# A change to a kernel

A Trainium2 kernel in raw Bass. Each change is traced through the code before it is run; then its result is given, and at the end why.

## The inputs

From the reference program:

~~~python
kernel_name = 'mk_conv_preact_d2_conv_nchw384_r4_25cd39'
_drawn_inputs = setup_inputs
def setup_inputs(seed: int=0):
    np.random.seed(seed)
    _w = jnp.asarray
    def _rec_inputs():
        import jax
        import jax.numpy as jnp
        _gk = jax.random.key(seed)
        x = -0.0002221 + 1 * jax.random.normal(jax.random.fold_in(_gk, 1), (16, 96, 16, 16), jnp.float32)
        return x
    x = _rec_inputs()
    def _L0_conv_setup():
        import jax, jax.numpy as jnp
        import numpy as np
        from jax import lax
        NUM_HEADS = 8
        EPS = 1e-12
        def _l2norm(t):
            n = jnp.sqrt(jnp.sum(t * t, axis=-1, keepdims=True))
            return t / jnp.maximum(n, EPS)
        key = jax.random.key(seed)
        k1, k2, k3, k4 = jax.random.split(key, 4)
        b, c, h, w = (16, 96, 16, 16)
        x = jax.random.normal(k1, (b, c, h, w), dtype=jnp.float32)
        w_qkv = jax.random.normal(k2, (3 * c, c), dtype=jnp.float32) * (1.0 / np.sqrt(c))
        w_dw = jax.random.normal(k3, (3 * c, 1, 3, 3), dtype=jnp.float32) * (1.0 / 3.0)
        w_proj = jax.random.normal(k4, (c, c), dtype=jnp.float32) * (1.0 / np.sqrt(c))
        temperature = jnp.ones((1, NUM_HEADS, 1, 1), dtype=jnp.float32)
        return {'x': x, 'w_qkv': w_qkv, 'w_dw': w_dw, 'w_proj': w_proj, 'temperature': temperature}
    _L0_conv_all = _L0_conv_setup()
    _L0_conv_in = {k: v for k, v in _L0_conv_all.items() if k in ('w_qkv', 'w_dw', 'w_proj', 'temperature')}
    del _L0_conv_all
    def _L1_conv_setup():
        import jax, jax.numpy as jnp
        import numpy as np
        B, C, H, W = (32, 96, 28, 28)
        E, HID, K = (4, 96, 2)
        key = jax.random.key(seed)
        ks = jax.random.split(key, 5)
        x = jax.random.normal(ks[0], (B, C, H, W), jnp.float32)
        gate_w = jax.random.normal(ks[1], (C, E), jnp.float32) * 0.02
        gate_b = jnp.zeros((E,), jnp.float32)
        w1 = jax.random.normal(ks[2], (E, HID, C), jnp.float32) * 0.02
        b1 = jnp.zeros((E, HID), jnp.float32)
        w2 = jax.random.normal(ks[3], (E, C, HID), jnp.float32) * 0.02
        b2 = jnp.zeros((E, C), jnp.float32)
        return {'x': x, 'gate_w': gate_w, 'gate_b': gate_b, 'w1': w1, 'b1': b1, 'w2': w2, 'b2': b2}
    _L1_conv_all = _L1_conv_setup()
    _L1_conv_in = {k: v for k, v in _L1_conv_all.items() if k in ('gate_w', 'gate_b', 'w1', 'b1', 'w2', 'b2')}
    del _L1_conv_all
    return {'x': x, 'L0_conv_w_qkv': _L0_conv_in['w_qkv'], 'L0_conv_w_dw': _L0_conv_in['w_dw'], 'L0_conv_w_proj': _L0_conv_in['w_proj'], 'L0_conv_temperature': _L0_conv_in['temperature'], 'L1_conv_gate_w': _L1_conv_in['gate_w'], 'L1_conv_gate_b': _L1_conv_in['gate_b'], 'L1_conv_w1': _L1_conv_in['w1'], 'L1_conv_b1': _L1_conv_in['b1'], 'L1_conv_w2': _L1_conv_in['w2'], 'L1_conv_b2': _L1_conv_in['b2']}
def setup_inputs(seed=0):
    import zlib
    import numpy as np
    out = dict(_drawn_inputs(seed))
    spreads = {'L0_conv_temperature': (1.0, 0.6),
     'L1_conv_gate_b': (0.0, 0.8),
     'L1_conv_b1': (0.0, 0.335),
     'L1_conv_b2': (0.0, 0.1)}
    factors = {'L1_conv_gate_w': 8.0}
    for name, (base, spread) in spreads.items():
        noise = np.random.default_rng([zlib.crc32(name.encode()), seed]).standard_normal(out[name].shape)
        drawn = base * np.exp(spread * noise) if base else spread * noise
        out[name] = jnp.asarray(drawn.astype(out[name].dtype))
    for name, factor in factors.items():
        out[name] = (out[name] * factor).astype(out[name].dtype)
    return out
~~~

## The kernel

This version passes the check below. Parts that the changes do not touch are left out, as marked.

~~~python
from contextlib import ExitStack
import concourse.bass as bass
from concourse import mybir
ALU = mybir.AluOpType
ACT = mybir.ActivationFunctionType
AX = mybir.AxisListType
F32 = mybir.dt.float32
F16 = mybir.dt.float16
BF16 = mybir.dt.bfloat16
B, C, H, W = 16, 96, 16, 16
HW = H * W
PAIRS = B // 2
T = 2 * HW
TILES = T // 128
TAPS = 9
HEADS = 8
D = C // HEADS
GROUP = C // 32
EXPERTS = 4
ED = EXPERTS * C
MT = ED // 128
QK = 2 * C
GN_EPS = 1e-5
L2_EPS = 1e-12
X_SCALE = 16.0
W_SCALE = 16.0
TINY = 1e-20
URANK = 6
U = 2 * URANK
VP = W + 2
VLEN = H * VP
PACKS = 6
NT = PAIRS * TILES
EARLY = 4 * TILES
HT = PAIRS * MT
CHAIN_COLS = [(0, 2), (2, 6), (6, 10), (10, 16), (16, 20), (20, 24), (24, 28), (28, 30), (30, 32)]
TURN_CHAIN = {0: 1, 1: 2, 3: 3, 4: 4, 6: 5}
X_CHAIN = [0, 1, 1, 2, 2, 3, 3, 3]
Y_CHAIN = [4, 4, 5, 5, 6, 6, 7, 8]
STATS_BEFORE = [1, 3, 5, 9, 10, 12, 14, 15, 16]
RELU_DVE = (2, 14, 17)
CONSTS = [("ident", 128), ("avg", C), ("dev", C), ("head", C), ("slot", D), ("tri", 16),
          ("sel", 2), ("part", 3)]
CONST_AT = {}
# ... lines 45 to 48 left out
CONST_W = _at
def build(nc, x, w_qkv, w_dw, w_proj, temperature, gate_w, gate_b, w1, b1, w2, b2, consts, out):
    ctx = ExitStack()
    with ctx:
        def sb(name, shape, dt=F32):
            return ctx.enter_context(nc.sbuf_tensor(name, shape, dt))
        def sem(name):
            return ctx.enter_context(nc.semaphore(name))
        cst = sb("cst", [128, CONST_W])
        def const(name, parts):
            a, b = CONST_AT[name]
            return cst[0:parts, a:b]
# ... lines 61 to 102 left out
        mv = sb("mv", [C, 32, 2])
        dev2 = sb("dev2", [C, 32])
        var_dev = sb("var_dev", [C, 32])
        var_eps = sb("var_eps", [C, 32])
        rstd = sb("rstd", [C, 32])
        shift = sb("shift", [C, 32])
# ... lines 109 to 146 left out
        beaten = sb("beaten", [128, NT, 16])
        rank = sb("rank", [128, NT, EXPERTS])
        chosen = sb("chosen", [128, 2, NT, EXPERTS])
        present = sb("present", [128, 3, 2, EXPERTS])
        top_all = sb("top_all", [128, 2, NT, EXPERTS])
        top = sb("top", [128, 2, NT])
        top_diff = sb("top_diff", [128, NT])
        top_exp = sb("top_exp", [128, NT])
# ... lines 155 to 180 left out
        def ps(name, width=512):
            return ctx.enter_context(nc.psum_tensor(name, [128, width], F32))
        qk_ps = [ps("qk_ps0"), ps("qk_ps1")]
        v_ps = ps("v_ps", 1024)
        sc_ps = ps("sc_ps")
        small_ps = ps("small_ps")
# ... lines 187 to 190 left out
        coef_ps = hid_ps[0:3]
        y_ps = [mix_ps[:, :], v_bank[1]]
        uT_bank = [sc_ps, out_ps, sc_ps, out_ps]
        MEAN, DEVI, VAR = 0, 32, 64
        SQ, RK = QK, QK + 4
        COUNT, BIAS = 0, 64
        def logit_ps(p):
# ... lines 198 to 223 left out
        dev_ready = sem("dev_ready")
# ... lines 225 to 227 left out
        rstd_ready = sem("rstd_ready")
        norm_done = sem("norm_done")
# ... lines 230 to 250 left out
        rk_taken = sem("rk_taken")
# ... lines 252 to 264 left out
        logit_free = sem("logit_free")
# ... lines 266 to 273 left out
        top_exp_ready = sem("top_exp_ready")
        present_ready = sem("present_ready")
# ... lines 276 to 282 left out
        u_ready = sem("u_ready")
        uT_done = sem("uT_done")
        u_taken = sem("u_taken")
# ... lines 286 to 291 left out
        out_dram = out.rearrange("(i b) c h w -> i c b (h w)", b=2)
        def wait(eng, s, value):
            if value > 0:
                eng.wait_ge(s, value)
        def chunk(c):
            return slice(0, EARLY) if c == 0 else slice(EARLY, NT)
        def pair_packed(i):
            return 16 * PACKS * (i // 2 if i % 2 == 0 else (i + 1) // 2)
        def inner(t, dx):
            return t[0:C, dx, :, 1:H + 1, :]
# ... lines 302 to 307 left out
        def by_dve(h):
            return sum(1 for n in RELU_DVE if n <= h)
# ... lines 310 to 314 left out
        def gate_beaten(eng, c):
            t = chunk(c)
            eng.wait_ge(compared, 3 * c + 1)
            eng.tensor_tensor(tied[:, t, :], ties[:, t, :],
                              const("tri", 128).unsqueeze(1).broadcast_to([128, t.stop - t.start, 16]), ALU.mult)\
               .then_inc(compared, 1)
            eng.wait_ge(compared, 3 * c + 2)
            eng.tensor_tensor(beaten[:, t, :], tied[:, t, :],
                              beats[:, t, :, :].rearrange("p t e j -> p t (e j)"), ALU.add).then_inc(compared, 1)
# ... lines 324 to 375 left out
        def _(eng):
# ... lines 377 to 395 left out
            def take_qk(i, b):
                eng.wait_ge(tile_done, TILES * i + 2 * b + 2)
                wait(eng, gram_done, i)
                src = qk_ps[b][:, 0:2 * QK].rearrange("p (t o) -> p t o", t=2)
                eng.copy(qk_sb[:, 2 * b:2 * b + 2, :], src)
                eng.activation(qk_sq[:, 2 * b:2 * b + 2, :], src, ACT.Square).then_inc(qk_taken, 1)
            def square_dev(k):
                lo, hi = CHAIN_COLS[k]
                eng.wait_ge(mean_ready, k + 1)
                eng.activation(dev2[:, lo:hi], small_ps[0:C, DEVI + lo:DEVI + hi], ACT.Square).then_inc(dev_ready, 1)
            def normalise(i):
                p = i % 2
                eng.wait_ge(norm_done, X_CHAIN[i] + 1)
                wait(eng, lo_mid, i - 1)
                for b in range(2):
                    a = eng.activation(xs[p][:, b * HW:(b + 1) * HW], x_sb[:, i, b * HW:(b + 1) * HW], ACT.Identity,
# ... lines 412 to 430 left out
            def heads_exp(a):
                eng.wait_ge(max_ready, a + 1)
                for b in range(2):
                    e = eng.activation(sc_exp[:, b, :], sc_qk[:, b, :], ACT.Exp, bias=neg_max[:, b:b + 1],
                                       accum_out=sc_sum[:, b:b + 1])
                e.then_inc(exp_ready, 1)
            def take_mix(a):
                eng.wait_ge(mix_done, a + 1)
                wait(eng, out_done, a)
                eng.copy(mix_sb[:, :, :], mix_ps[0:C, 0:QK].rearrange("p (b o) -> p b o", b=2)).then_inc(mix_ready, 1)
            def normalise2(i):
                at = 16 + 2 * i
                eng.wait_ge(norm_done, Y_CHAIN[i] + 1)
                wait(eng, gate_done, i - 3)
                wait(eng, xn2_lo_ready, i - 3)
                for b in range(2):
                    a = eng.activation(xn2[i % 4][:, b * HW:(b + 1) * HW], x_sb[:, i, b * HW:(b + 1) * HW],
                                       ACT.Identity, scale=rstd[:, at + b:at + b + 1], bias=shift[:, at + b:at + b + 1])
                a.then_inc(xn2_ready, 1)
                eng.wait_ge(xn2_ready, i + 1)
                eng.copy(xn2_hi[:, i, :], xn2[i % 4][:, :]).then_inc(xn2_hi_ready, 1)
            def relu(h):
                m, n = h // MT, h % MT
                eng.wait_ge(hid_done, h + 1)
                eng.activation(hidden[:, m, n, :], hid_ps[h % 4], ACT.Relu, bias=b1_scaled[:, n:n + 1])\
                   .then_inc(hid_by_act, 1)
            def gate_exps(c):
                eng.wait_ge(g_in_ready, c + 1)
                eng.activation(g_exp[:, chunk(c), :], g_in[:, chunk(c), :], ACT.Exp).then_inc(g_exp_ready, 1)
            def top_exps(c):
                eng.wait_ge(top_diff_ready, c + 1)
                eng.activation(top_exp[:, chunk(c)], top_diff[:, chunk(c)], ACT.Exp).then_inc(top_exp_ready, 1)
            def take_u(n):
                eng.wait_ge(uT_done, n + 1)
                eng.copy(u_sb[:, n * 1024:(n + 1) * 1024],
                         uT_bank[n][0:U, :].bitcast(BF16)[:, 0:1024]).then_inc(u_taken, 1)
            square_dev(0)
            normalise(0)
# ... lines 469 to 473 left out
            for i in range(PAIRS):
# ... lines 475 to 488 left out
                take_qk(i, 0)
                if i >= 5:
                    normalise2(i - 5)
                if i == 0:
                    copy_late()
                if i == PAIRS - 1:
                    normalise2(3)
                if i >= 1:
                    heads_exp(i - 1)
            take_qk(7, 1)
            take_mix(6)
            relu(0)
            square_dev(6)
            relu(1)
            relu(3)
            normalise2(4)
            heads_exp(7)
            square_dev(7)
            relu(4)
            take_mix(7)
            relu(5)
            relu(6)
            gate_exps(0)
            relu(7)
            normalise2(5)
            square_dev(8)
            relu(8)
            normalise2(6)
            relu(9)
            relu(10)
            relu(11)
            normalise2(7)
            top_exps(0)
            relu(12)
            relu(13)
            gate_exps(1)
            relu(15)
            relu(16)
            take_u(0)
            for h in range(18, HT):
                relu(h)
            eng.wait_ge(bias_done, 1)
            eng.copy(bias32[:, :], small_ps[0:U, BIAS:BIAS + C]).then_inc(bias_copied, 1)
            take_u(1)
            top_exps(1)
            take_u(2)
            take_u(3)
        @block.gpsimd
        def _(eng):
# ... lines 538 to 552 left out
            def low_xn2(i):
                eng.wait_ge(xn2_hi_ready, i + 1)
                eng.tensor_tensor(xn2_lo[:, i, :], xn2[i % 4][:, :], xn2_hi[:, i, :], ALU.subtract)\
                   .then_inc(xn2_lo_ready, 1)
            def sum_squares(a):
                sq = qk_sq[:, :, :].rearrange("p (b h) o -> p b h o", b=2)
                eng.wait_ge(qk_taken, 2 * a + 2)
                eng.tensor_tensor(sq_sum[:, :, :], sq[:, :, 0, :], sq[:, :, 1, :], ALU.add).then_inc(sq_ready, 1)
            def head_rnorm(a):
                eng.wait_ge(norm2_ready, a + 1)
                eng.tensor_tensor(rnorm[:, :], norm2[:, :], minus_half[:, 0:4], ALU.pow).then_inc(rnorm_ready, 1)
            def root(k):
                lo, hi = CHAIN_COLS[k]
                eng.wait_ge(eps_ready, k + 1)
                eng.tensor_tensor(rstd[:, lo:hi], var_eps[:, lo:hi], minus_half[:, 0:hi - lo], ALU.pow)\
                   .then_inc(rstd_ready, 1)
# ... lines 569 to 579 left out
                    root(TURN_CHAIN[i])
                if i >= 5:
                    low_xn2(i - 5)
            sum_squares(7)
            head_rnorm(7)
            root(6)
            low_xn2(3)
            root(7)
            low_xn2(4)
            gate_beaten(eng, 0)
            root(8)
            low_xn2(5)
            low_xn2(6)
            low_xn2(7)
            steps = [0]
            def step(ins):
                steps[0] += 1
                ins.then_inc(bias_step, 1)
                eng.wait_ge(bias_step, steps[0])
# ... lines 599 to 611 left out
        def _(eng):
# ... lines 613 to 626 left out
            def conv_taps(i, n, first, last):
# ... lines 628 to 659 left out
                if last == TAPS:
                    mm.then_inc(tile_done, 1)
            def keep_warm(n, to=qk_ps[1]):
                for _ in range(n):
                    eng.matmul(to[:, 0:128], ones[:, :], ones[:, :], start=True, stop=True)
            def norm_means(k, gates):
                lo, hi = CHAIN_COLS[k]
                eng.wait_ge(mv_ready, k + 1)
                wait(eng, norm_done, k)
                wait(eng, logit_free, gates)
                if k == 0:
                    eng.wait_ge(in_c, 16)
                eng.matmul(small_ps[0:C, MEAN + lo:MEAN + hi], const("avg", C), mv[:, lo:hi, 0], start=True, stop=True)
                eng.matmul(small_ps[0:C, DEVI + lo:DEVI + hi], const("dev", C), mv[:, lo:hi, 0], start=True, stop=True)\
                   .then_inc(mean_ready, 1)
            def norm_vars(k):
                lo, hi = CHAIN_COLS[k]
                eng.wait_ge(vd_ready, k + 1)
                eng.matmul(small_ps[0:C, VAR + lo:VAR + hi], const("avg", C), var_dev[:, lo:hi], start=True, stop=True)\
                   .then_inc(var_ready, 1)
            def project_v(i):
                p = i % 2
                eng.wait_ge(hi_mid, i + 1)
                eng.wait_ge(lo_mid, i + 1)
                wait(eng, tap_done, 8 * i)
                if i == 0:
                    eng.wait_ge(wv_set, 2)
                    eng.wait_ge(v_zero, 1)
                for b in range(2):
                    to = v_bank[b][0:C, VP:VP + VLEN].rearrange("c (h w) -> c h w", w=VP)[:, :, 2:VP]
                    for n, (wt, xt) in enumerate(((wv_hi, x_a), (wv_lo, x_a), (wv_hi, x_lo))):
                        mm = eng.matmul(to, wt[:, :], inner(xt[p], 1)[:, b], start=(n == 0), stop=(n == 2))
                mm.then_inc(v_ready, 1)
            def gram(a):
                eng.wait_ge(qk_taken, 2 * a + 2)
                wait(eng, rk_taken, a)
                for b in range(2):
                    for h in range(2):
                        eng.matmul(sc_ps[0:C, b * C:(b + 1) * C], qk_sb[:, 2 * b + h, 0:C],
                                   qk_sb[:, 2 * b + h, C:QK], start=(h == 0), stop=(h == 1))
            def norms(a):
                eng.wait_ge(sq_ready, a + 1)
                if a == 0:
                    eng.wait_ge(ones_set, 2)
                for b in range(2):
                    for kind in range(2):
                        at = SQ + 2 * kind + b
                        mm = eng.matmul(sc_ps[0:C, at:at + 1], sq_sum[:, b, kind * C:(kind + 1) * C],
                                        ones[:, 0:1], start=True, stop=True)
                mm.then_inc(gram_done, 1)
            def spread_rk(a):
                eng.wait_ge(diag_ready, a + 1)
                eng.matmul(sc_ps[0:C, RK:RK + 2 * D], const("head", C), k_diag[:, :, :].rearrange("p b e -> p (b e)"),
                           start=True, stop=True).then_inc(rk_done, 1)
            def mix_heads(a):
                eng.wait_ge(attn_ready, a + 1)
                if a == 0:
                    eng.wait_ge(late_set, 2)
                    eng.wait_ge(w1_lo_set, 1)
                for b in range(2):
                    mm = eng.matmul(mix_ps[0:C, b * C:(b + 1) * C], attn[:, b, :], wprojT[:, :], start=True, stop=True)
                mm.then_inc(mix_done, 1)
            def apply_mix(a):
                eng.wait_ge(mix_ready, a + 1)
                eng.wait_ge(tap_done, 8 * (a + 1))
                wait(eng, x1_done, a)
                for b in range(2):
                    mm = eng.matmul(out_ps[0:C, b * HW:(b + 1) * HW], mix_sb[:, b, :],
                                    v_acc[a % 3][:, b, :].rearrange("c (h w) -> c h w", w=VP)[:, :, 0:W],
                                    start=True, stop=True)
                mm.then_inc(out_done, 1)
            def gate(p, chains, mixes):
                eng.wait_ge(xn2_ready, p + 1)
                wait(eng, logit_free, p)
                if p < 3:
                    eng.wait_ge(norm_done, chains)
                else:
                    eng.wait_ge(mix_ready, mixes)
                for t in range(TILES):
                    mm = eng.matmul(logit_ps(p)[:, 4 * t:4 * t + 4], xn2[p % 4][:, t * 128:(t + 1) * 128],
                                    gate_w_sb[:, :], start=True, stop=True)
                mm.then_inc(gate_done, 1)
            def first(h):
                m, n = h // MT, h % MT
                if h >= 4:
                    wait_hidden_taken(eng, h - 4)
                elif h < 2:
                    eng.wait_ge(qk_taken, 2 * PAIRS - 1 + h)
                else:
                    eng.wait_ge(tap_done, 8 * PAIRS)
                if n == 0:
                    eng.wait_ge(xn2_lo_ready, m + 1)
                to = hid_ps[h % 4]
                eng.matmul(to, w1_hi[:, n, :], xn2_hi[:, m, :], start=True, stop=False)
                eng.matmul(to, w1_lo[:, n, :], xn2_hi[:, m, :], start=False, stop=False)
                eng.matmul(to, w1_hi[:, n, :], xn2_lo[:, m, :], start=False, stop=True).then_inc(hid_done, 1)
# ... lines 756 to 762 left out
            for i in range(PAIRS):
# ... lines 764 to 786 left out
                if i == 0:
                    prepare_late()
                if i >= 5:
                    gate(i - 5, {5: 5, 6: 6, 7: 6}[i], 0)
                if i + 1 < PAIRS:
                    project_v(i + 1)
            first(0)
            mix_heads(6)
            gram(7)
            norm_means(6, 3)
            first(1)
            norms(7)
            apply_mix(6)
            norm_vars(6)
            first(2)
            first(3)
            spread_rk(7)
            first(4)
            norm_means(7, 3)
            first(5)
            mix_heads(7)
            norm_vars(7)
            first(6)
            apply_mix(7)
            gate(3, 0, 8)
            first(7)
            gate(4, 0, 8)
            first(8)
            norm_means(8, 3)
            gate(5, 0, 8)
            first(9)
            norm_vars(8)
            first(10)
            gate(6, 0, 8)
            first(11)
            first(12)
            first(13)
            gate(7, 0, 8)
            first(14)
            def turn_u(n):
                for s in range(8):
                    mm = eng.transpose(uT_bank[n][0:U, :].bitcast(BF16)[:, s * 128:(s + 1) * 128],
                                       u_tok[:, 8 * n + s, :], ident_bf[:, :])
                mm.then_inc(uT_done, 1)
            eng.wait_ge(u_ready, 1)
            eng.wait_ge(rk_taken, PAIRS)
            eng.wait_ge(x1_done, PAIRS)
            turn_u(0)
            turn_u(1)
            for h in (15, 16, 17, 18):
                first(h)
            eng.wait_ge(present_ready, 1)
            eng.wait_ge(norm_done, 9)
            both = present[:, 2, :, :]
            eng.matmul(small_ps[0:U, COUNT:COUNT + 2 * EXPERTS], ones[:, 0:U], both.rearrange("p r e -> p (r e)"),
                       start=True, stop=True)
            for r in range(2):
# ... lines 844 to 886 left out
            eng.wait_ge(spread_ready, 1)
            eng.wait_ge(u_taken, 1)
            for m in range(MT):
                coef(0, m)
            keep_warm(3, mix_ps[:, 256:512])
            eng.wait_ge(u_taken, 2)
            second(0)
            second(1)
            eng.wait_ge(u_ready, 2)
            turn_u(2)
            turn_u(3)
            second(2)
            eng.wait_ge(u_taken, 4)
            for i in range(3, PAIRS - 1):
                second(i)
            last_second(PAIRS - 1)
        @block.vector
        def _(eng):
# ... lines 905 to 990 left out
            def x_stats(i):
                eng.wait_ge(in_x[i], 16)
                image_stats(i, 2 * i)
            def x1_stats(i):
                eng.wait_ge(x1_done, i + 1)
                image_stats(i, 16 + 2 * i)
            def channel_means(k):
                eng.wait_ge(stats_done, STATS_BEFORE[k])
                for at in range(*CHAIN_COLS[k]):
                    s = eng.bn_aggr(mv[:, at, :], stats[:, at, :])
                s.then_inc(mv_ready, 1)
            def add_dev(k):
                lo, hi = CHAIN_COLS[k]
                eng.wait_ge(mv_ready, k + 1)
                eng.wait_ge(dev_ready, k + 1)
                eng.tensor_tensor(var_dev[:, lo:hi], mv[:, lo:hi, 1], dev2[:, lo:hi], ALU.add).then_inc(vd_ready, 1)
            def add_eps(k):
                lo, hi = CHAIN_COLS[k]
                eng.wait_ge(var_ready, k + 1)
                eng.tensor_scalar(var_eps[:, lo:hi], small_ps[0:C, VAR + lo:VAR + hi], GN_EPS, X_SCALE ** -2,
                                  ALU.add, ALU.mult).then_inc(eps_ready, 1)
            def make_shift(k):
                lo, hi = CHAIN_COLS[k]
                eng.wait_ge(rstd_ready, k + 1)
                eng.scalar_tensor_tensor(out=shift[:, lo:hi], in0=small_ps[0:C, MEAN + lo:MEAN + hi], scalar=-1.0,
                                         in1=rstd[:, lo:hi], op0=ALU.mult, op1=ALU.mult).then_inc(norm_done, 1)
            OUTER = [(dy, dx) for dy in (-1, 0, 1) for dx in (-1, 0, 1) if (dy, dx) != (0, 0)]
            def taps(i, lo, hi):
                if lo == 0:
                    eng.wait_ge(v_init, i + 1)
# ... lines 1021 to 1026 left out
            def add_mix(a):
                eng.wait_ge(out_done, a + 1)
                eng.tensor_tensor(x_sb[:, a, :], x_sb[:, a, :], out_ps[0:C, :], ALU.add).then_inc(x1_done, 1)
# ... lines 1030 to 1040 left out
            def head_factors(a):
                eng.wait_ge(rnorm_ready, a + 1)
                eng.tensor_tensor(k_diag[:, :, :], const("slot", C).unsqueeze(1).broadcast_to([C, 2, D]),
                                  rnorm[:, 2:4].unsqueeze(2).broadcast_to([C, 2, D]), ALU.mult)\
                   .then_inc(diag_ready, 1)
                eng.tensor_scalar(q_fac[:, :], rnorm[:, 0:2], temp_sb[:, 0:1], None, ALU.mult).then_inc(qfac_set, 1)
            def head_max(a):
                eng.wait_ge(rk_done, a + 1)
                eng.wait_ge(picked_set, a + 1)
                eng.tensor_tensor(sc_k[:, :, :], picked[:, :, :],
                                  sc_ps[0:C, RK:RK + 2 * D].rearrange("p (b e) -> p b e", b=2), ALU.mult)\
                   .then_inc(rk_taken, 1)
                eng.wait_ge(rk_taken, a + 1)
                eng.wait_ge(qfac_set, a + 1)
                wait(eng, exp_ready, a)
                eng.tensor_tensor(sc_qk[:, :, :], sc_k[:, :, :], q_fac[:, :].unsqueeze(2).broadcast_to([C, 2, D]),
                                  ALU.mult).then_inc(score_set, 1)
                eng.wait_ge(score_set, a + 1)
                eng.tensor_reduce(neg_max[:, :], sc_qk[:, :, :], AX.X, ALU.max, negate=True).then_inc(max_ready, 1)
            def head_attn(a):
                eng.wait_ge(exp_ready, a + 1)
                eng.reciprocal(sc_rec[:, :], sc_sum[:, :]).then_inc(rec_set, 1)
                eng.wait_ge(rec_set, a + 1)
                wait(eng, mix_done, a)
                for b in range(2):
                    s = eng.scalar_tensor_tensor(out=attn[:, b, :].rearrange("p (h e) -> p h e", h=HEADS),
                                                 in0=sc_exp[:, b, :].unsqueeze(1).broadcast_to([C, HEADS, D]),
                                                 scalar=sc_rec[:, b:b + 1],
                                                 in1=const("head", C).rearrange("p (h e) -> p h e", h=HEADS),
                                                 op0=ALU.mult, op1=ALU.mult)
                s.then_inc(attn_ready, 1)
            def take_logits(p):
                eng.wait_ge(gate_done, p + 1)
                eng.scalar_tensor_tensor(
                    out=logits[:, p, :, :], in0=logit_ps(p).rearrange("p (t e) -> p t e", t=TILES),
                    scalar=1.0 / X_SCALE, in1=gate_b_sb[:, :].unsqueeze(1).broadcast_to([128, TILES, EXPERTS]),
                    op0=ALU.mult, op1=ALU.add).then_inc(logit_free, 1)
            def relu(h):
                m, n = h // MT, h % MT
                eng.wait_ge(hid_done, h + 1)
                eng.tensor_scalar(hidden[:, m, n, :], hid_ps[h % 4], b1_scaled[:, n:n + 1], 0.0, ALU.add, ALU.max)\
                   .then_inc(hid_by_dve, 1)
            steps = [0]
            def step(ins):
                steps[0] += 1
                ins.then_inc(g_step, 1)
                eng.wait_ge(g_step, steps[0])
            def gate_logits(c):
                t = chunk(c)
                flat = logits[:, :, :, :].rearrange("p i t e -> p (i t) e")[:, t, :]
                eng.wait_ge(logit_free, EARLY // TILES if c == 0 else PAIRS)
                step(eng.tensor_reduce(g_max[:, t], flat, AX.X, ALU.max))
                eng.tensor_tensor(g_in[:, t, :], flat, g_max[:, t].unsqueeze(2).broadcast_to(list(flat.shape)),
                                  ALU.subtract).then_inc(g_in_ready, 1)
            def gate_compare(c):
                t = chunk(c)
                every = [128, t.stop - t.start, EXPERTS, EXPERTS]
                score_j = g_exp[:, t, :].unsqueeze(2).broadcast_to(every)
                score_e = g_exp[:, t, :].unsqueeze(3).broadcast_to(every)
                eng.wait_ge(g_exp_ready, c + 1)
                eng.tensor_tensor(beats[:, t, :, :], score_j, score_e, ALU.is_gt)
                eng.tensor_tensor(ties[:, t, :].rearrange("p t (e j) -> p t e j", e=EXPERTS), score_j, score_e,
                                  ALU.is_equal).then_inc(compared, 1)
            def gate_rank(c):
                t = chunk(c)
                eng.wait_ge(compared, 3 * c + 3)
                step(eng.tensor_reduce(rank[:, t, :], beaten[:, t, :].rearrange("p t (e j) -> p t e j", e=EXPERTS),
                                       AX.X, ALU.add))
            def gate_present(c):
                t = chunk(c)
                eng.tensor_scalar(chosen[:, 0, t, :], rank[:, t, :], 0.0, None, ALU.is_equal)
                step(eng.tensor_scalar(chosen[:, 1, t, :], rank[:, t, :], 1.0, None, ALU.is_equal))
                step(eng.tensor_reduce(present[:, c, :, :], chosen[:, :, t, :].rearrange("p r t e -> p r e t"),
                                       AX.X, ALU.max))
                if c == 1:
                    eng.tensor_tensor(present[:, 2, :, :], present[:, 0, :, :], present[:, 1, :, :], ALU.max)\
                       .then_inc(present_ready, 1)
            def gate_scores(c):
                t = chunk(c)
                n = t.stop - t.start
                step(eng.tensor_reduce(g_sum[:, t], g_exp[:, t, :], AX.X, ALU.add))
                step(eng.reciprocal(g_rec[:, t], g_sum[:, t]))
                step(eng.tensor_tensor(g_prob[:, t, :], g_exp[:, t, :],
                                       g_rec[:, t].unsqueeze(2).broadcast_to([128, n, EXPERTS]), ALU.mult))
                step(eng.tensor_tensor(top_all[:, :, t, :], chosen[:, :, t, :],
                                       g_prob[:, t, :].unsqueeze(1).broadcast_to([128, 2, n, EXPERTS]), ALU.mult))
                step(eng.tensor_reduce(top[:, :, t], top_all[:, :, t, :], AX.X, ALU.add))
                eng.tensor_tensor(top_diff[:, t], top[:, 1, t], top[:, 0, t], ALU.subtract).then_inc(top_diff_ready, 1)
            def gate_weights(c):
                t = chunk(c)
                eng.wait_ge(top_exp_ready, c + 1)
                step(eng.tensor_scalar(top_den[:, t], top_exp[:, t], 1.0, None, ALU.add))
                step(eng.reciprocal(top_w[:, 0, t], top_den[:, t]))
                step(eng.tensor_tensor(top_w[:, 1, t], top_exp[:, t], top_w[:, 0, t], ALU.mult))
            def gate_parts(c):
                t = chunk(c)
                n = t.stop - t.start
                step(eng.tensor_copy(tw_hi[:, :, t], top_w[:, :, t]))
                step(eng.tensor_tensor(tw_rest[:, :, t], top_w[:, :, t], tw_hi[:, :, t], ALU.subtract))
                step(eng.tensor_copy(tw_mid[:, :, t], tw_rest[:, :, t]))
                step(eng.tensor_tensor(tw_lo[:, :, t], tw_rest[:, :, t], tw_mid[:, :, t], ALU.subtract))
                for part, at, k in ((tw_hi, 0, 3), (tw_mid, 3, 2), (tw_lo, 5, 1)):
                    s = eng.tensor_copy(
                        u_tok[:, t, :].rearrange("p t (r u) -> p r t u", r=2)[:, :, :, at:at + k],
                        part[:, :, t].unsqueeze(3).broadcast_to([128, 2, n, k]))
                s.then_inc(u_ready, 1)
# ... lines 1147 to 1172 left out
            for i in range(1, PAIRS):
# ... lines 1174 to 1189 left out
                head_max(i - 1)
                if i >= 2:
                    add_mix(i - 2)
                    x1_stats(i - 2)
                head_attn(i - 1)
                if i == 1:
                    x_stats(5)
                if i == 2:
# ... lines 1198 to 1200 left out
                    channel_means(TURN_CHAIN[i + 1])
                if i >= 5:
                    take_logits(i - 5)
            channel_means(6)
            head_norms(7)
            add_dev(6)
            head_scores(7)
            add_mix(6)
            x1_stats(6)
            head_factors(7)
            add_eps(6)
            channel_means(7)
            head_max(7)
            make_shift(6)
            relu(2)
            head_attn(7)
            add_dev(7)
            add_eps(7)
            add_mix(7)
            x1_stats(7)
            channel_means(8)
            make_shift(7)
            take_logits(3)
            gate_logits(0)
            take_logits(4)
            add_dev(8)
            gate_compare(0)
            take_logits(5)
            add_eps(8)
            gate_rank(0)
            gate_present(0)
            make_shift(8)
            gate_scores(0)
            take_logits(6)
            gate_weights(0)
            gate_parts(0)
            take_logits(7)
            gate_logits(1)
            relu(14)
            gate_compare(1)
            gate_beaten(eng, 1)
            gate_rank(1)
            gate_present(1)
            relu(17)
            eng.wait_ge(count_done, 1)
            eng.tensor_scalar(on_rows[:, :], small_ps[0:U, COUNT:COUNT + 2 * EXPERTS], 1.0, None, ALU.min)
            eng.tensor_scalar(on_cols[:, :], small_ps[0:EXPERTS, 16:16 + U], 1.0, None, ALU.min)\
# ... lines 1248 to 1255 left out
            def mix(i):
                wait(eng, y_done, i - 1)
                for m in range(MT):
                    wait_hidden_taken(eng, MT * i + m)
                    eng.wait_ge(coef_done, MT * i + m + 1)
                    eng.tensor_tensor(h_mixed[i % 2][:, m, :], hidden[:, i, m, :], coef_ps[m], ALU.mult)\
                       .then_inc(mixed_done, 1)
            def add(i):
                eng.wait_ge(y_done, i + 1)
                wait(eng, stored[i % 2], 16 * (i // 2))
                eng.tensor_tensor(out_sb[i % 2][:, :], x_sb[:, i, :], y_ps[i % 2][0:C, :], ALU.add)\
                   .then_inc(y_taken, 1)
            mix(0)
            gate_scores(1)
            mix(1)
            gate_weights(1)
            gate_parts(1)
            add(0)
            mix(2)
            add(1)
            for i in range(3, PAIRS):
# ... lines 1277 to 1301 left out
_INS = ["x", "L0_conv_w_qkv", "L0_conv_w_dw", "L0_conv_w_proj", "L0_conv_temperature", "L1_conv_gate_w",
        "L1_conv_gate_b", "L1_conv_w1", "L1_conv_b1", "L1_conv_w2", "L1_conv_b2"]
def kernel(**inputs):
# ... lines 1305 to 1310 left out
    for name, a in named:
        arrays[f"in_{name}"] = a
        args.append(nc.dram_tensor(f"in_{name}", a.shape, mybir.dt.from_np(a.dtype), kind="ExternalInput").ap())
    out = nc.dram_tensor("out_0", (B, C, H, W), F32, kind="ExternalOutput").ap()
# ... lines 1315 to 1318 left out
~~~

## The check

Each version is built for the chip and then run in the instruction-level simulator with its race detector on. The run must end, and the outputs must be finite and agree with the reference within bounds. A version can fail by a data race, a semaphore race, a deadlock, NaN or inf, wrong values, a read of memory that it has not written, or a refusal by the build. The simulator fills memory that was never written with NaN and refuses most reads of bytes that still belong to an earlier tile.

## Change 1, to the kernel above

~~~diff
--- before.py
+++ after.py
@@ -31,14 +31,15 @@
 VLEN = H * VP
 PACKS = 6
 NT = PAIRS * TILES
-EARLY = 4 * TILES
+CHUNKS = [(0, 2), (2, 5), (5, PAIRS)]
+SCORED = [(0, 2), (2, PAIRS)]
 HT = PAIRS * MT
-CHAIN_COLS = [(0, 2), (2, 6), (6, 10), (10, 16), (16, 20), (20, 24), (24, 28), (28, 30), (30, 32)]
-TURN_CHAIN = {0: 1, 1: 2, 3: 3, 4: 4, 6: 5}
+CHAIN_COLS = [(0, 2), (2, 6), (6, 10), (10, 16), (16, 20), (20, 24), (24, 26), (26, 30), (30, 32)]
+TURN_CHAIN = {0: 1, 1: 2, 3: 3, 4: 4, 6: 5, 7: 6}
 X_CHAIN = [0, 1, 1, 2, 2, 3, 3, 3]
-Y_CHAIN = [4, 4, 5, 5, 6, 6, 7, 8]
-STATS_BEFORE = [1, 3, 5, 9, 10, 12, 14, 15, 16]
-RELU_DVE = (2, 14, 17)
+Y_CHAIN = [4, 4, 5, 5, 6, 7, 7, 8]
+STATS_BEFORE = [1, 3, 5, 9, 10, 12, 13, 15, 16]
+RELU_DVE = (2, 4, 6, 8, 13, 15)
 CONSTS = [("ident", 128), ("avg", C), ("dev", C), ("head", C), ("slot", D), ("tri", 16),
           ("sel", 2), ("part", 3)]
 CONST_AT = {}
@@ -147,7 +148,7 @@
         beaten = sb("beaten", [128, NT, 16])
         rank = sb("rank", [128, NT, EXPERTS])
         chosen = sb("chosen", [128, 2, NT, EXPERTS])
-        present = sb("present", [128, 3, 2, EXPERTS])
+        present = sb("present", [128, 5, 2, EXPERTS])
         top_all = sb("top_all", [128, 2, NT, EXPERTS])
         top = sb("top", [128, 2, NT])
         top_diff = sb("top_diff", [128, NT])
@@ -294,7 +295,9 @@
             if value > 0:
                 eng.wait_ge(s, value)
         def chunk(c):
-            return slice(0, EARLY) if c == 0 else slice(EARLY, NT)
+            return slice(CHUNKS[c][0] * TILES, CHUNKS[c][1] * TILES)
+        def scored(c):
+            return slice(SCORED[c][0] * TILES, SCORED[c][1] * TILES)
         def pair_packed(i):
             return 16 * PACKS * (i // 2 if i % 2 == 0 else (i + 1) // 2)
         def inner(t, dx):
@@ -447,6 +450,7 @@
                     a = eng.activation(xn2[i % 4][:, b * HW:(b + 1) * HW], x_sb[:, i, b * HW:(b + 1) * HW],
                                        ACT.Identity, scale=rstd[:, at + b:at + b + 1], bias=shift[:, at + b:at + b + 1])
                 a.then_inc(xn2_ready, 1)
+            def high_xn2(i):
                 eng.wait_ge(xn2_ready, i + 1)
                 eng.copy(xn2_hi[:, i, :], xn2[i % 4][:, :]).then_inc(xn2_hi_ready, 1)
             def relu(h):
@@ -459,7 +463,7 @@
                 eng.activation(g_exp[:, chunk(c), :], g_in[:, chunk(c), :], ACT.Exp).then_inc(g_exp_ready, 1)
             def top_exps(c):
                 eng.wait_ge(top_diff_ready, c + 1)
-                eng.activation(top_exp[:, chunk(c)], top_diff[:, chunk(c)], ACT.Exp).then_inc(top_exp_ready, 1)
+                eng.activation(top_exp[:, scored(c)], top_diff[:, scored(c)], ACT.Exp).then_inc(top_exp_ready, 1)
             def take_u(n):
                 eng.wait_ge(uT_done, n + 1)
                 eng.copy(u_sb[:, n * 1024:(n + 1) * 1024],
@@ -489,48 +493,51 @@
                 take_qk(i, 0)
                 if i >= 5:
                     normalise2(i - 5)
+                    high_xn2(i - 5)
                 if i == 0:
                     copy_late()
                 if i == PAIRS - 1:
                     normalise2(3)
+                    high_xn2(3)
                 if i >= 1:
                     heads_exp(i - 1)
             take_qk(7, 1)
             take_mix(6)
+            gate_exps(0)
             relu(0)
-            square_dev(6)
+            normalise2(4)
             relu(1)
+            heads_exp(7)
+            high_xn2(4)
+            take_mix(7)
             relu(3)
-            normalise2(4)
-            heads_exp(7)
             square_dev(7)
-            relu(4)
-            take_mix(7)
             relu(5)
-            relu(6)
-            gate_exps(0)
+            square_dev(8)
+            gate_exps(1)
+            normalise2(5)
+            normalise2(6)
+            normalise2(7)
+            high_xn2(5)
             relu(7)
-            normalise2(5)
-            square_dev(8)
-            relu(8)
-            normalise2(6)
+            top_exps(0)
             relu(9)
             relu(10)
+            high_xn2(6)
+            gate_exps(2)
             relu(11)
-            normalise2(7)
-            top_exps(0)
             relu(12)
-            relu(13)
-            gate_exps(1)
-            relu(15)
+            high_xn2(7)
+            relu(14)
+            take_u(0)
             relu(16)
-            take_u(0)
+            relu(17)
             for h in range(18, HT):
                 relu(h)
             eng.wait_ge(bias_done, 1)
             eng.copy(bias32[:, :], small_ps[0:U, BIAS:BIAS + C]).then_inc(bias_copied, 1)
+            top_exps(1)
             take_u(1)
-            top_exps(1)
             take_u(2)
             take_u(3)
         @block.gpsimd
@@ -580,14 +587,14 @@
                     root(TURN_CHAIN[i])
                 if i >= 5:
                     low_xn2(i - 5)
+            low_xn2(3)
             sum_squares(7)
             head_rnorm(7)
-            root(6)
-            low_xn2(3)
+            gate_beaten(eng, 0)
+            low_xn2(4)
             root(7)
-            low_xn2(4)
-            gate_beaten(eng, 0)
             root(8)
+            gate_beaten(eng, 1)
             low_xn2(5)
             low_xn2(6)
             low_xn2(7)
@@ -716,6 +723,8 @@
                 if a == 0:
                     eng.wait_ge(late_set, 2)
                     eng.wait_ge(w1_lo_set, 1)
+                if a == PAIRS - 1:
+                    eng.wait_ge(logit_free, 4)
                 for b in range(2):
                     mm = eng.matmul(mix_ps[0:C, b * C:(b + 1) * C], attn[:, b, :], wprojT[:, :], start=True, stop=True)
                 mm.then_inc(mix_done, 1)
@@ -790,39 +799,35 @@
                     gate(i - 5, {5: 5, 6: 6, 7: 6}[i], 0)
                 if i + 1 < PAIRS:
                     project_v(i + 1)
+            gram(7)
+            mix_heads(6)
             first(0)
-            mix_heads(6)
-            gram(7)
-            norm_means(6, 3)
+            norms(7)
             first(1)
-            norms(7)
             apply_mix(6)
-            norm_vars(6)
+            spread_rk(7)
             first(2)
             first(3)
-            spread_rk(7)
+            gate(3, 0, 7)
             first(4)
+            keep_warm(2, small_ps[:, 256:512])
+            mix_heads(7)
+            first(5)
+            apply_mix(7)
             norm_means(7, 3)
-            first(5)
-            mix_heads(7)
+            gate(4, 0, 8)
             norm_vars(7)
             first(6)
-            apply_mix(7)
-            gate(3, 0, 8)
+            norm_means(8, 3)
             first(7)
-            gate(4, 0, 8)
+            norm_vars(8)
             first(8)
-            norm_means(8, 3)
+            first(9)
             gate(5, 0, 8)
-            first(9)
-            norm_vars(8)
-            first(10)
             gate(6, 0, 8)
-            first(11)
-            first(12)
-            first(13)
             gate(7, 0, 8)
-            first(14)
+            for h in (10, 11, 12, 13, 14, 15):
+                first(h)
             def turn_u(n):
                 for s in range(8):
                     mm = eng.transpose(uT_bank[n][0:U, :].bitcast(BF16)[:, s * 128:(s + 1) * 128],
@@ -832,12 +837,11 @@
             eng.wait_ge(rk_taken, PAIRS)
             eng.wait_ge(x1_done, PAIRS)
             turn_u(0)
-            turn_u(1)
-            for h in (15, 16, 17, 18):
+            for h in (16, 17, 18):
                 first(h)
-            eng.wait_ge(present_ready, 1)
+            eng.wait_ge(present_ready, 2)
             eng.wait_ge(norm_done, 9)
-            both = present[:, 2, :, :]
+            both = present[:, 4, :, :]
             eng.matmul(small_ps[0:U, COUNT:COUNT + 2 * EXPERTS], ones[:, 0:U], both.rearrange("p r e -> p (r e)"),
                        start=True, stop=True)
             for r in range(2):
@@ -889,15 +893,17 @@
             for m in range(MT):
                 coef(0, m)
             keep_warm(3, mix_ps[:, 256:512])
+            second(0)
+            eng.wait_ge(u_ready, 2)
+            turn_u(1)
+            turn_u(2)
             eng.wait_ge(u_taken, 2)
-            second(0)
             second(1)
-            eng.wait_ge(u_ready, 2)
-            turn_u(2)
+            eng.wait_ge(u_taken, 3)
             turn_u(3)
-            second(2)
-            eng.wait_ge(u_taken, 4)
-            for i in range(3, PAIRS - 1):
+            for i in range(2, PAIRS - 1):
+                if i == 5:
+                    eng.wait_ge(u_taken, 4)
                 second(i)
             last_second(PAIRS - 1)
         @block.vector
@@ -1088,7 +1094,7 @@
             def gate_logits(c):
                 t = chunk(c)
                 flat = logits[:, :, :, :].rearrange("p i t e -> p (i t) e")[:, t, :]
-                eng.wait_ge(logit_free, EARLY // TILES if c == 0 else PAIRS)
+                eng.wait_ge(logit_free, CHUNKS[c][1])
                 step(eng.tensor_reduce(g_max[:, t], flat, AX.X, ALU.max))
                 eng.tensor_tensor(g_in[:, t, :], flat, g_max[:, t].unsqueeze(2).broadcast_to(list(flat.shape)),
                                   ALU.subtract).then_inc(g_in_ready, 1)
@@ -1113,10 +1119,14 @@
                 step(eng.tensor_reduce(present[:, c, :, :], chosen[:, :, t, :].rearrange("p r t e -> p r e t"),
                                        AX.X, ALU.max))
                 if c == 1:
-                    eng.tensor_tensor(present[:, 2, :, :], present[:, 0, :, :], present[:, 1, :, :], ALU.max)\
+                    eng.tensor_tensor(present[:, 3, :, :], present[:, 0, :, :], present[:, 1, :, :], ALU.max)\
+                       .then_inc(present_ready, 1)
+                if c == 2:
+                    eng.wait_ge(present_ready, 1)
+                    eng.tensor_tensor(present[:, 4, :, :], present[:, 2, :, :], present[:, 3, :, :], ALU.max)\
                        .then_inc(present_ready, 1)
             def gate_scores(c):
-                t = chunk(c)
+                t = scored(c)
                 n = t.stop - t.start
                 step(eng.tensor_reduce(g_sum[:, t], g_exp[:, t, :], AX.X, ALU.add))
                 step(eng.reciprocal(g_rec[:, t], g_sum[:, t]))
@@ -1127,13 +1137,13 @@
                 step(eng.tensor_reduce(top[:, :, t], top_all[:, :, t, :], AX.X, ALU.add))
                 eng.tensor_tensor(top_diff[:, t], top[:, 1, t], top[:, 0, t], ALU.subtract).then_inc(top_diff_ready, 1)
             def gate_weights(c):
-                t = chunk(c)
+                t = scored(c)
                 eng.wait_ge(top_exp_ready, c + 1)
                 step(eng.tensor_scalar(top_den[:, t], top_exp[:, t], 1.0, None, ALU.add))
                 step(eng.reciprocal(top_w[:, 0, t], top_den[:, t]))
                 step(eng.tensor_tensor(top_w[:, 1, t], top_exp[:, t], top_w[:, 0, t], ALU.mult))
             def gate_parts(c):
-                t = chunk(c)
+                t = scored(c)
                 n = t.stop - t.start
                 step(eng.tensor_copy(tw_hi[:, :, t], top_w[:, :, t]))
                 step(eng.tensor_tensor(tw_rest[:, :, t], top_w[:, :, t], tw_hi[:, :, t], ALU.subtract))
@@ -1190,8 +1200,12 @@
                 head_max(i - 1)
                 if i >= 2:
                     add_mix(i - 2)
+                if i == PAIRS - 1:
+                    head_attn(i - 1)
+                if i >= 2:
                     x1_stats(i - 2)
-                head_attn(i - 1)
+                if i < PAIRS - 1:
+                    head_attn(i - 1)
                 if i == 1:
                     x_stats(5)
                 if i == 2:
@@ -1201,47 +1215,50 @@
                     channel_means(TURN_CHAIN[i + 1])
                 if i >= 5:
                     take_logits(i - 5)
-            channel_means(6)
+            gate_logits(0)
+            gate_compare(0)
             head_norms(7)
-            add_dev(6)
             head_scores(7)
+            head_factors(7)
+            head_max(7)
             add_mix(6)
+            take_logits(3)
+            head_attn(7)
             x1_stats(6)
-            head_factors(7)
-            add_eps(6)
             channel_means(7)
-            head_max(7)
-            make_shift(6)
+            gate_rank(0)
+            gate_present(0)
             relu(2)
-            head_attn(7)
+            add_mix(7)
             add_dev(7)
-            add_eps(7)
-            add_mix(7)
             x1_stats(7)
             channel_means(8)
+            add_eps(7)
+            take_logits(4)
+            gate_logits(1)
+            add_dev(8)
             make_shift(7)
-            take_logits(3)
-            gate_logits(0)
-            take_logits(4)
-            add_dev(8)
-            gate_compare(0)
-            take_logits(5)
+            relu(4)
             add_eps(8)
-            gate_rank(0)
-            gate_present(0)
+            gate_compare(1)
             make_shift(8)
             gate_scores(0)
+            relu(6)
+            take_logits(5)
             take_logits(6)
+            take_logits(7)
+            gate_logits(2)
+            gate_rank(1)
+            gate_present(1)
+            gate_compare(2)
+            gate_beaten(eng, 2)
+            gate_rank(2)
+            gate_present(2)
             gate_weights(0)
             gate_parts(0)
-            take_logits(7)
-            gate_logits(1)
-            relu(14)
-            gate_compare(1)
-            gate_beaten(eng, 1)
-            gate_rank(1)
-            gate_present(1)
-            relu(17)
+            relu(8)
+            relu(13)
+            relu(15)
             eng.wait_ge(count_done, 1)
             eng.tensor_scalar(on_rows[:, :], small_ps[0:U, COUNT:COUNT + 2 * EXPERTS], 1.0, None, ALU.min)
             eng.tensor_scalar(on_cols[:, :], small_ps[0:EXPERTS, 16:16 + U], 1.0, None, ALU.min)\
@@ -1267,9 +1284,9 @@
                    .then_inc(y_taken, 1)
             mix(0)
             gate_scores(1)
-            mix(1)
             gate_weights(1)
             gate_parts(1)
+            mix(1)
             add(0)
             mix(2)
             add(1)
~~~

### Trace

1. The hunks in order.
 - Constants: `EARLY` becomes `CHUNKS` and `SCORED`. Chains 6 and 7 become columns (24,26) and (26,30), `TURN_CHAIN` gains `7: 6`, and `Y_CHAIN`, `STATS_BEFORE` and `RELU_DVE` follow.
 - `present` grows from 3 to 5 slots. `chunk` is rewritten and `scored` is new.
 - ScalarE: `normalise2` is split, with `high_xn2` separate; `top_exps` uses `scored`; the tail is reordered.
 - GpSimd: tail reordered, `root(6)` leaves it, `gate_beaten(eng, 1)` is added.
 - TensorE: `mix_heads(7)` waits `logit_free` 4. The tail is reordered, with a `keep_warm` on `small_ps` and `gate(3, 0, 7)`. `turn_u(1)` moves behind `u_ready` 2.
 - VectorE: `gate_logits`, `gate_present` and the score functions use the new ranges. `head_attn` moves in turn 7, the tail is reordered, and `gate_parts(1)` moves before `mix(1)`.

2. Ranges. TILES = 512/128 = 4 and NT = 32. `chunk` gives 0..8, 8..20, 20..32; `scored` gives 0..8, 8..32. `gate_scores(1)` reads `chosen` and `g_exp` over 8..32, and it stands after `gate_present(2)` on VectorE, so all its sources are written. `turn_u(0)` reads tokens 0..8 after `u_ready` 1, and `gate_parts(0)` fills exactly these. Closed.

3. Relu split. VectorE names 2, 4, 6, 8, 13, 15. ScalarE names 0, 1, 3, 5, 7, 9, 10, 11, 12, 14, 16, 17, then 18 to 23. Every h appears once and the VectorE list equals `RELU_DVE`. Closed.

4. `present`. Slots 0, 1, 2 are written per chunk; slot 3 = max(0,1) with `present_ready` 1; slot 4 = max(2,3) after `eng.wait_ge(present_ready, 1)`. TensorE waits 2 and reads slot 4. Each slot is written before its read. Closed.

5. Chain 6. `channel_means(TURN_CHAIN[i + 1])` at i = 6 follows `x1_stats(4)`. Statistics done then are 8 + 5 = 13 = `STATS_BEFORE[6]`, and columns 24, 25 belong to image 4. `Y_CHAIN[4]` = 6 agrees. Chain 7 covers images 5 and 6 after 15 statistics, and chain 8 image 7 after 16. Closed.

6. Does `gate(2)` in turn 7 write its bank while chain 6 is still read? The call waits `norm_done` 6, from `{5: 5, 6: 6, 7: 6}`, which is unchanged, though turn 7 now holds chain 6, whose `make_shift(6)` brings 7. If `logit_ps(2)` lies in `small_ps`, as the `logit_free` waits of `norm_means` suggest, VectorE's reads of VAR and MEAN could meet a TensorE write to one bank. The Trainium skill's PSUM page says two engines on one bank and quadrant collide whatever the address. `logit_ps` and the loop's chain lines are left out, and another wait there might order the two. This stays a possibility only.

7. `mix_ps`. `gate(3, 0, 7)` waits for `take_mix(6)`, the seventh `mix_ready`. `mix_heads(7)` waits `logit_free` 4, so `take_logits(3)` has finished. On VectorE `take_logits(3)` stands before `head_attn(7)`, and `gate(3)` stands before `mix_heads(7)` on TensorE, so no cycle appears there. The `keep_warm` on `small_ps` follows `gate(3)`, which waited `logit_free` 3. Closed.

8. The first tail stretch. TensorE `gram(7)` needs `qk_taken` 16 and `rk_taken` 7, both supplied by `take_qk(7, 1)` and `head_max(6)`. `mix_heads(6)` needs `attn_ready` 7 from turn 7. ScalarE `gate_exps(0)` needs `g_in_ready` 1 from `gate_logits(0)`, the first VectorE tail call. GpSimd `gate_beaten(eng, 0)` follows `gate_compare(0)`. These advance.

9. Chain 7. VectorE `channel_means(7)` gives `mv_ready` 8. TensorE `norm_means(7, 3)` waits `norm_done` 7, which `make_shift(6)` of turn 7 provides, then raises `mean_ready` to 8. ScalarE `square_dev(7)` raises `dev_ready` to 8; `add_dev(7)` gives `vd_ready` 8; `norm_vars(7)` gives `var_ready` 8; `add_eps(7)` gives `eps_ready` 8; GpSimd `root(7)` gives `rstd_ready` 8. At this point `norm_done` is still 7.

10. Chain 8, where the VectorE order changed. It now reads `add_eps(7)`, `take_logits(4)`, `gate_logits(1)`, `add_dev(8)`, `make_shift(7)`. Formerly `make_shift(7)` came before `add_dev(8)`. What does `add_dev(8)` need?
 - `eng.wait_ge(mv_ready, k + 1)`: 9, met by `channel_means(8)` earlier in the queue.
 - `eng.wait_ge(dev_ready, k + 1)`: 9. The ninth increment of `dev_ready` is from `square_dev(8)`.
 - `square_dev(8)` waits `mean_ready` 9. The ninth increment comes from `norm_means(8, 3)`.
 - `norm_means` holds `wait(eng, norm_done, k)`, so k = 8 needs `norm_done` ≥ 8.
 - `norm_done` is incremented by `make_shift`, once per call. Calls 0 to 6 give 7; the eighth is `make_shift(7)`.
 - `make_shift(7)` stands behind `add_dev(8)` on the same VectorE stream.

11. Could some other path break this ring? The printed `.then_inc(norm_done, 1)` is the one in `make_shift`, and the printed `.then_inc(mean_ready, 1)` is the one in `norm_means`. VectorE has no way past its own wait: the Trainium skill's PSUM page states that VectorE's queue is strict FIFO, and a wait stops its stream. ScalarE has `square_dev(8)` after `relu(5)`, and `relu(5)` needs only `hid_done` 6 from TensorE, before the ring; nothing there raises `norm_done`. The suspicion does not close: VectorE waits on ScalarE, ScalarE on TensorE, TensorE on VectorE.

12. Are the values reachable a different way, with `norm_done` already 8 from an extra call in the loop? `TURN_CHAIN` has values 1 to 6, and chain 0 precedes it; that is seven chains, and the tail names `make_shift(7)` and `make_shift(8)` alone. `gate(4)`'s logits, the later waits of `normalise2(5)` on `norm_done` 8 and everything after them never come.

13. Weighing. The ring in step 10 is met on every schedule and rests on printed lines: `add_dev(8)` before `make_shift(7)`, with `wait(eng, norm_done, k)` between them through TensorE. The bank question of step 6 would come earlier in the run, but it depends on lines left out and on orderings that may exist. The forecast is a run that stops, with VectorE held at `dev_ready` 9, TensorE at `norm_done` 8 and ScalarE at `mean_ready` 9.

Verdict before the run: it deadlocks (chance of passing: 3 in 100).

### Result

The version failed with a data race.

~~~text
PsumBankConflict: PSUM bank conflict (core 0): PE WRITE(small_ps) and the earlier DVE READ(small_ps) both use PSUM bank 5, partitions 0-31, and nothing orders them: the earlier instruction is DVE instruction #248 and engine PE is only synchronized with DVE instructions through #244.
Prior Instruction I-2510 : DVE TensorScalarPtr wait:S[rstd_ready]>=7 out=[dt.float32@shift_set+24:[[32, 96], [1, 2]]] in=[dt.float32@small_ps_set+24:[[512, 96], [1, 2]], -1, dt.float32@rstd_set+24:[[32, 96], [1, 2]]] op0=AluOpType.mult reverse0=False op1=AluOpType.mult reverse1=False apply_transpose=False is_tensor_scalar_addr=False is_scalar_tensor_tensor=True is_tensor_tensor_scan=False negate_second_output=False  update:S[norm_done]++1
Current Instruction I-1683 :  PE Matmult wait:S[norm_done]>=6 out=[dt.float32@small_ps_set+128:[[512, 128], [1, 4]]] in=[dt.float32@gate_w_sb_set:[[4, 96], [1, 4]], dt.float32@xn2_2_set:[[512, 96], [1, 128]]] start_tensor_calc=True stop_tensor_calc=True tile_size=(128, 128) tile_position=(0, 0) 
~~~

## Trying a fix

Step 6 found this fault: DVE #248 is `make_shift(6)`, raising `norm_done` to 7, while PE `gate(2)` waits only for 6. Turn 7 needs 7. Step 10's ring, hidden behind it, is mended too by placing `make_shift(7)` before `add_dev(8)`.

~~~diff
--- before.py
+++ after.py
@@ -797,5 +797,5 @@
                     prepare_late()
                 if i >= 5:
-                    gate(i - 5, {5: 5, 6: 6, 7: 6}[i], 0)
+                    gate(i - 5, {5: 5, 6: 6, 7: 7}[i], 0)
                 if i + 1 < PAIRS:
                     project_v(i + 1)
@@ -1237,6 +1237,6 @@
             take_logits(4)
             gate_logits(1)
+            make_shift(7)
             add_dev(8)
-            make_shift(7)
             relu(4)
             add_eps(8)
~~~

`gate(2)` now follows the last chain 6 read, and `take_logits(2)` stands later on VectorE, so no printed ring arises. `make_shift(7)` supplies `norm_done` 8 before `add_dev(8)` waits, and `root(7)` needs nothing behind it. Left-out loop lines likely put chain 6 before the gate, as turn 6 does for chain 5. The rest of the reordered tail, which has not run yet, is the main risk. Chance of passing: 84 in 100.

The patched version passed the check.

The run confirms that both edits together give a passing version; neither hunk was tested alone, so the ring is shown by the code only, and the patched version was not run on a chip. The patch cures the fault and keeps the change. It gives up the overlap of `gate(2)` with the end of chain 6, and chain 8's `add_dev(8)` ahead of `make_shift(7)`. The forecast's reading of the left-out loop lines was a guess; the pass agrees with it.

## Why change 1 failed

The PSUM page's rule is by bank and quadrant, so disjoint columns do not help. Before the change, chain 6 ran in the tail, where `norm_means(6, 3)` waited for `logit_free` 3, after `gate(2)`'s logits were taken; 6 was then enough.

A chip could be harmed too: such a meeting raises `PSUM_COLLISION`, and the reader mostly gets wrong data. It takes an actual overlap in time; not run.

The trace in hindsight. Step 6 found the exact place and pair, then left it as "a possibility only", and step 13 ranked it below the ring. It assumed another wait might order the two. The waits printed in `gate` do not: `xn2_ready` 3 comes from `normalise2(2)`, which needs `norm_done` `Y_CHAIN[2] + 1` = 6, and `logit_free` 2 concerns earlier logits. The message shows that no left-out wait does either. That `gate` waits on `norm_done` for `p < 3`, while `norm_means` waits on `logit_free`, pointed to a shared bank.

The ring of step 10 follows from the printed lines, but lies in the tail, after turn 7. The failing run stopped before it, and the patched version no longer holds it, so no run showed it.

Step 12 is wrong on `gate(4)`: it precedes `norm_means(8, 3)` on TensorE, so its logits do come.

To carry over. When work on a shared PSUM bank moves into an earlier turn, recount every literal semaphore threshold in that turn that guards the bank, here the `norm_done` 6 that had to become 7. A fault met earlier in the run outranks a certain one that lies later.
